# A change to a kernel

A Trainium2 kernel in raw Bass. Each change is traced through the code before it is run; then its result is given, and at the end why.

## The inputs

From the reference program:

~~~python
kernel_name = 'mk_decoder_postln_d1_seqx_r8_f287f1'
~~~

The reference program's inputs, by name, type and shape:

~~~text
x: float32 [32, 64, 128]
ctx_1024: float32 [32, 64, 128]
L0_attn_wq_sem: float32 [128, 64]
L0_attn_wk_sem: float32 [128, 64]
L0_attn_wq_geo: float32 [128, 64]
L0_attn_wk_geo: float32 [128, 64]
L0_attn_wv: float32 [128, 128]
L0_attn_wo: float32 [128, 128]
L0_attn_k_sem_null: float32 [64]
L0_attn_k_geo_null: float32 [64]
L0_attn_v_null: float32 [128]
L0_xattn_Wq: float32 [128, 128]
L0_xattn_bq: float32 [128]
L0_xattn_Wk: float32 [128, 128]
L0_xattn_bk: float32 [128]
L0_xattn_Wv: float32 [128, 128]
L0_xattn_bv: float32 [128]
L0_xattn_Wo: float32 [128, 128]
L0_xattn_bo: float32 [128]
L0_ffn_W1: float32 [8, 128, 512]
L0_ffn_b1: float32 [8, 512]
L0_ffn_W2: float32 [8, 512, 128]
L0_ffn_b2: float32 [8, 128]
L0_ffn_Wr: float32 [128, 8]
L0_ffn_br: float32 [8]
~~~

## The kernel

This version passes the check below. Parts that the changes do not touch are left out, as marked.

~~~python
from contextlib import ExitStack
import numpy as np
import concourse.bass as bass
from concourse import mybir
ALU = mybir.AluOpType
ACT = mybir.ActivationFunctionType
AX = mybir.AxisListType
F32 = mybir.dt.float32
BF16 = mybir.dt.bfloat16
I32 = mybir.dt.int32
U32 = mybir.dt.uint32
P = 128
B, T, D = 32, 64, 128
H, HD = 16, 8
E, F = 8, 512
NT = B * T // P
BPT = P // T
EPS = 1e-5
STRIPS, HPS = 4, 4
FC = F // P
SLOTS = (NT * P + E * (P - 1)) // P
# ... lines 22 to 27 stand in the diff
          ("band", 128), ("batch_ind", 2), ("rev8", 8), ("thresholds", 16), ("before8", 64),
          ("slot_j", SLOTS), ("minus_half", 16), ("causal", T), ("earlier", P)]
COL, _at = {}, 0
for _n, _w in CONSTS:
# ... lines 32 to 34 left out
class Tile:
    def __init__(self, c, i=None, U=1):
        self.c, self.i, self.U = c, i, U
        self.n = c if i is None else i * U + c
    def __add__(self, k):
        return Tile(self.c + k, self.i, self.U)
    def ring(self, size):
        return self.c % size
    def turn(self, size):
        return self.c // size if self.i is None else self.i * (self.U // size) + self.c // size
def run_steps(eng, step, total, U, tail):
    looped = (total - tail) // U
    with eng.Fori(0, looped) as i:
        for c in range(U):
            step(Tile(c, i, U), False)
    for n in range(looped * U, total):
        step(Tile(n), True)
def decoder_layer(nc, a, out):
    with ExitStack() as ctx:
        def sb(name, shape, dt=F32):
            return ctx.enter_context(nc.sbuf_tensor(name, shape, dt))
# ... lines 56 to 58 left out
        ps = ctx.enter_context(nc.psum_tensor("ps", [P, 8, 512], F32))
        consts = sb("consts", [P, NCONST])
        cb = sb("cb", [P, 128 + 512 + 128 + 128], BF16)
        wqk, wv, wo = sb("wqk", [P, 384]), sb("wv", [P, P]), sb("wo", [P, P])
# ... lines 63 to 67 left out
        b1_bc, b2_bc = sb("b1_bc", [P, E * F]), sb("b2_bc", [P, E * D])
        x_all, ctx_all = sb("x_all", [P, NT, D]), sb("ctx_all", [P, NT, D])
        pad_row = sb("pad_row", [P, ROW])
        token_ids = sb("token_ids", [P, NT], I32)
        def const(name, parts=P):
            lo, hi = COL[name]
            return consts[0:parts, lo:hi]
        ident = const("ident")
# ... lines 76 to 85 stand in the diff
        probsT, nullT = sb("probsT", [P, 2, 8, P]), sb("nullT", [16, 2, P])
        rden, attnT = sb("rden", [P, 2, P]), sb("attnT", [P, 2, P])
        y_all, y2_all = sb("y_all", [P, NT, D]), sb("y2_all", [P, NT, D])
        stats, mv, mv2 = sb("stats", [P, NT, 6]), sb("mv", [P, NT]), sb("mv2", [P, NT])
# ... lines 90 to 98 left out
        rows = sb("rows", [P, NT, ROW])
        lg, lmax, lex = sb("lg", [P, NT, E]), sb("lmax", [P, NT]), sb("lex", [P, NT, E])
        lsum, eqr, first, onehot = sb("lsum", [P, NT]), sb("eqr", [P, NT, E]), sb("first", [P, NT]), sb("onehot", [P, NT, E], BF16)
        slot_f, slot_a, slots = sb("slot_f", [P, NT, E]), sb("slot_a", [P, NT]), sb("slots", [P, NT], U32)
        cnt, over, ntile = sb("cnt", [P, E]), sb("over", [P, E, 16]), sb("ntile", [P, E])
# ... lines 104 to 118 stand in the diff
            circ_ready ctx_in_ready x1b_ready ctxT_done ctxT_ready mix_done y2_ready y2_stats y2_all_ready
# ... lines 120 to 174 stand in the diff
            nc.gpsimd.memset(v_pad[:, :, :], 0.0).then_inc(S["pads_zero"], 1)
            pool.dma_start(ctx_all[:, :, :], a["ctx"].rearrange("(t p) d -> p t d", p=P)).then_inc(S["ctx_all_in"], 16)
            pool.dma_start(xattn_w[:, :, :], a["xattn_w"]).then_inc(S["weights_in"], 16)
            pool.dma_start(bo_bc[:, :], a["bo"].partition_broadcast(P)).then_inc(S["weights_in"], 16)
            pool.dma_start(wr[:, :], a["wr"]).then_inc(S["weights_in"], 16)
            pool.dma_start(br_bc[:, :], a["br"].partition_broadcast(P)).then_inc(S["weights_in"], 16)
            pool.dma_start(token_ids[:, :], a["token_ids"]).then_inc(S["ids_in"], 16)
            pool.dma_start(pad_row[:, :], a["pad_row"].partition_broadcast(P)).then_inc(S["pad_row_in"], 16)
            pool.wait_ge(S["pad_row_in"], 16)
            pool.dma_start(rows_dram.rearrange("(j p) r -> p j r", p=P),
                           pad_row[:, :].unsqueeze(1).to_broadcast([P, SLOTS, ROW])).then_inc(S["slots_empty"], 16)
            pool.dma_start(w1[:, :], a["w1"]).then_inc(S["ffn_in"], 16)
            pool.dma_start(w2[:, :], a["w2"]).then_inc(S["ffn_in"], 16)
            pool.dma_start(b1_bc[:, :], a["b1"].partition_broadcast(P)).then_inc(S["ffn_in"], 16)
# ... lines 189 to 205 stand in the diff
            inverse_std(0, "eps_ready", "rstd_ready")
            pool.wait_ge(S["ctx_all_in"], 16)
            pool.wait_ge(S["x1_ready"], NT)
            pool.wait_ge(S["bvo_ready"], 1)
            def mix_inputs(t, _):
                r = t.ring(2)
                if t.i is not None and t.c >= 2 or t.i is None and t.c >= 2:
                    turn = count_first(pool, t.n - 1)
                    pool.wait_ge(S["y2_ready"], turn)
                nc.gpsimd.tensor_copy(ctx_in[:, r, :], ctx_all[:, bass.ds(t.n, 1), :].squeeze(1)).then_inc(S["ctx_in_ready"], 1)
                nc.gpsimd.tensor_tensor(x1b[:, r, :], y_all[:, bass.ds(t.n, 1), :].squeeze(1), bvo[:, :], ALU.add).then_inc(S["x1b_ready"], 1)
# ... lines 217 to 222 left out
            def keep_rows(t, _):
                turn = count_first(pool, t.n + 1)
                pool.wait_ge(S["x2_ready"], turn)
                nc.gpsimd.tensor_copy(rows[:, bass.ds(t.n, 1), 0:D].squeeze(1), x2_in[:, t.ring(2), :]).then_inc(S["rows_ready"], 1)
            run_steps(pool, keep_rows, NT, 2, 0)
            pool.wait_ge(S["slots_ready"], 1)
            pool.wait_ge(S["gate_ready"], 1)
            pool.wait_ge(S["rows_ready"], NT)
            pool.wait_ge(S["slots_empty"], 16)
            for t in range(NT):
                pool.indirect_dma_start(out=rows_dram, out_offset=bass.IndirectOffsetOnAxis(ap=slots[:, t:t + 1], axis=0),
# ... lines 234 to 257 stand in the diff
                nc.tensor.transpose(qkT_ps[:, 0:128], roped[:, r, 0:128], ident)
# ... lines 259 to 305 stand in the diff
                for ab in range(2):
                    for s in range(STRIPS):
# ... lines 308 to 315 stand in the diff
            project(Tile(0))
            turn_qk(Tile(0))
# ... lines 318 to 337 stand in the diff
            for t in range(NT):
                last = nc.tensor.matmul(sums_ps[:, BPT * t:BPT * (t + 1)], ctx_all[:, t, :], const("batch_ind"), start=True, stop=True)
            last.then_inc(S["sums_k"], 1)
# ... lines 341 to 344 left out
            for t in range(NT):
                last = nc.tensor.matmul(sums_ps[:, B + BPT * t:B + BPT * (t + 1)], y_all[:, t, :], const("batch_ind"), start=True, stop=True)
            last.then_inc(S["sums_ready"], 1)
# ... lines 348 to 351 left out
            nc.tensor.matmul(ps[0:B, 3, 0:8], sqk[:, 2, :], const("chan8"), start=True, stop=True).then_inc(S["mean_done"], 1)
# ... lines 353 to 391 left out
            def router_step(t, static):
# ... lines 393 to 395 left out
                nc.tensor.matmul(lg_ps[:, bass.ds(t.n * E, E)], x2T[:, t.ring(2), :], wr[:, :], start=True, stop=True).then_inc(S["logits_done"], 1)
# ... lines 397 to 400 left out
            nc.tensor.matmul(ps[:, 1, 0:128], tri_b, oh, start=True, stop=False, skip_group_check=True)
            for s in range(1, NT):
                nc.tensor.matmul(ps[:, 1, E * s:128], ones_b, oh[:, 0:128 - E * s], start=False, stop=(s == NT - 1), skip_group_check=True)
            for t in range(NT):
                last = nc.tensor.matmul(ps[:, 2, 0:E], ones_b, oh[:, E * t:E * (t + 1)], start=(t == 0), stop=(t == NT - 1))
            last.then_inc(S["ranks_done"], 1)
            def gxT_ps(r):
                return ps[:, 4 + r, 0:P]
# ... lines 409 to 416 stand in the diff
                pe.wait_ge(S["gxT_ready"], t.n + 1)
                if t.i is not None or t.c >= 2:
                    pe.wait_ge(S["hid_ready"], t.n - 1)
                nc.tensor.matmul(ps[:, r, :], gxT[:, r, :], w1[:, bass.ds(e * F, F)], start=True, stop=True).then_inc(S["up_done"], 1)
            def turn_hidden(t):
                r = t.ring(2)
                pe.wait_ge(S["gel_ready"], t.n + 1)
                for c in range(FC):
                    last = nc.tensor.transpose(ps[:, 2 + r, c * P:(c + 1) * P], gel[:, r, c * P:(c + 1) * P], ident)
                last.then_inc(S["gelT_done"], 1)
            def down(t, static):
                r = t.ring(2)
                e = pe.value_load(e_i[0:1, bass.ds(t.n, 1)], min_val=0, max_val=E - 1)
                pe.wait_ge(S["gelT_ready"], t.n + 1)
                if not static or t.c >= 2:
                    pe.wait_ge(S["z_a"], t.n - 1)
                for c in range(FC):
                    last = nc.tensor.matmul(y_ps(r), gelT[:, r, c * P:(c + 1) * P], w2[:, bass.ds(e * (FC * D) + c * D, D)],
                                            start=(c == 0), stop=(c == FC - 1))
                last.then_inc(S["down_done"], 1)
            pe.wait_ge(S["e_ready"], 1)
            pe.wait_ge(S["ffn_in"], 64)
# ... lines 439 to 491 stand in the diff
                act.wait_ge(S["ctxT_done"], t.n + 1)
                copy(ctxT[:, t.ring(2), :], ps[:, 4 + t.ring(2), 0:128]).then_inc(S["ctxT_ready"], 1)
            run_steps(act, take_ctx, NT, 2, 0)
            def take_x2(t, _):
                act.wait_ge(S["x2T_done"], t.n + 1)
                copy(x2T[:, t.ring(2), :], ps[:, 4 + t.ring(2), 0:128]).then_inc(S["x2T_ready"], 1)
            run_steps(act, take_x2, NT, 2, 0)
            act.wait_ge(S["ld_ready"], 1)
            nc.scalar.activation(lex[:, :, :], lg[:, :, :], ACT.Exp).then_inc(S["lex_ready"], 1)
            def take_rows(t):
                act.wait_ge(S["gxT_done"], t.n + 1)
                copy(gxT[:, t.ring(2), :], ps[:, 4 + t.ring(2), 0:P]).then_inc(S["gxT_ready"], 1)
            def gelu(t):
                r = t.ring(2)
                act.wait_ge(S["hid_ready"], t.n + 1)
                nc.scalar.activation(gel[:, r, :], hid[:, r, :], ACT.Gelu).then_inc(S["gel_ready"], 1)
            def take_hidden(t):
                r = t.ring(2)
                act.wait_ge(S["gelT_done"], t.n + 1)
# ... lines 511 to 524 stand in the diff
            route_step = [0]
            def chained(ins, name="route"):
                route_step[0] += 1
                ins.then_inc(S["route"], 1)
                dve.wait_ge(S["route"], route_step[0])
            def rope(t):
                r = t.ring(2)
                dve.wait_ge(S["proj_done"], t.n + 1)
                main = proj_ps[:, 0:256].rearrange("p (h c) -> p h c", c=HD)
# ... lines 534 to 564 stand in the diff
                v.reciprocal(rden[:, r, :], den_ps).then_inc(S["attn_r"], 1)
# ... lines 566 to 578 stand in the diff
            v.tensor_copy(mask_b.rearrange("p (h k) -> p h k", k=T), const("causal").unsqueeze(1).to_broadcast([P, 8, T]))
            v.tensor_copy(tri_b, const("earlier"))
            v.memset(ones_b, 1.0).then_inc(S["bf16_ready"], 1)
            v.tensor_scalar(knull[:, :], const("head16"), cols[:, 0:1], None, ALU.mult).then_inc(S["knull_ready"], 1)
# ... lines 583 to 603 stand in the diff
                chained(v.tensor_tensor(mean[:, :], even, odd, ALU.add))
                chained(v.tensor_scalar(mean[:, :], mean[:, :], 0.5, None, ALU.mult))
                chained(v.tensor_tensor(var_eps[:, k, :], m2e, m2o, ALU.add))
                chained(v.tensor_tensor(mean_gap[:, :], mean_gap[:, :], mean_gap[:, :], ALU.mult))
                chained(v.tensor_scalar(var_eps[:, k, :], var_eps[:, k, :], 1.0 / D, EPS, ALU.mult, ALU.add))
                v.scalar_tensor_tensor(var_eps[:, k, :], mean_gap[:, :], 0.25, var_eps[:, k, :], ALU.mult, ALU.add).then_inc(S[done], 1)
            def normed(k, mean_var, source, target, ready, done):
                dve.wait_ge(S[ready], 1)
                def one(t, _):
                    target_ap = target(t)
                    v.tensor_scalar(target_ap, source[:, bass.ds(t.n, 1), :].squeeze(1), mean_var[:, bass.ds(t.n, 1)],
                                    rstd[:, k, bass.ds(t.n, 1)], ALU.subtract, ALU.mult).then_inc(S[done], 1)
                return one
            dve.wait_ge(S["y_all_ready"], NT)
# ... lines 618 to 662 left out
            def mix_step(t, static):
# ... lines 664 to 670 left out
                turn = count_first(dve, t.n + 1)
# ... lines 672 to 722 left out
            v.tensor_tensor(slot_f[:, :, :], slot_f[:, :, :], onehot[:, :, :], ALU.mult).then_inc(S["slot2"], 1)
            dve.wait_ge(S["slot2"], 1)
            v.tensor_reduce(slot_a[:, :], slot_f[:, :, :], AX.X, ALU.add).then_inc(S["slot3"], 1)
            dve.wait_ge(S["slot3"], 1)
            v.tensor_copy(slots[:, :], slot_a[:, :]).then_inc(S["slots_ready"], 1)
            v.tensor_tensor(ge[:, :, :], const("slot_j").unsqueeze(2).to_broadcast([P, SLOTS, E]),
                            end_t[:, :].unsqueeze(1).to_broadcast([P, SLOTS, E]), ALU.is_ge).then_inc(S["ge_ready"], 1)
            dve.wait_ge(S["ge_ready"], 1)
            v.tensor_reduce(e_f[:, :], ge[:, :, :], AX.X, ALU.add).then_inc(S["ef_ready"], 1)
            dve.wait_ge(S["ef_ready"], 1)
            v.tensor_scalar(e_i[:, :], e_f[:, :], float(E - 1), None, ALU.min).then_inc(S["e_ready"], 1)
            def add_b1(t):
                r = t.ring(2)
# ... lines 736 to 751 stand in the diff
                turn = count_first(dve, t.n + 1)
                dve.wait_ge(S["z_st"], turn)
# ... lines 754 to 780 stand in the diff
    p = np.arange(P)
    c["ident"] = np.eye(P)
    ang = (p % T).astype(np.float32)[:, None] * (1.0 / 10000.0 ** (np.arange(0, 4, 2, dtype=np.float32) / 4)).astype(np.float32)[None]
    cos, sin = np.cos(ang), np.sin(ang)
    c["cos8"] = np.concatenate([cos, cos, np.ones((P, 4))], 1)
    c["sin4"] = np.concatenate([-sin, sin], 1)
    c["strip"] = (p[:, None] // 32 == np.arange(STRIPS)[None])
# ... lines 788 to 810 left out
def value_rows():
    r = np.arange(P)
    s, ab, half, d = r // 32, r // 16 % 2, r // 8 % 2, r % 8
# ... lines 814 to 831 left out
        "wqk": np.concatenate([headed(g[L + "wq_geo"], g[L + "wq_sem"]), headed(g[L + "wk_geo"], g[L + "wk_sem"]),
                               swapped(g[L + "wq_geo"]), swapped(g[L + "wk_geo"])], 1),
# ... lines 834 to 848 left out
~~~

## The check

Each version is built for the chip and then run in the instruction-level simulator with its race detector on. The run must end, and the outputs must be finite and agree with the reference within bounds. A version can fail by a data race, a semaphore race, a deadlock, NaN or inf, wrong values, a read of memory that it has not written, or a refusal by the build. The simulator fills memory that was never written with NaN and refuses most reads of bytes that still belong to an earlier tile.

## Change 1, to the kernel above

~~~diff
--- before.py
+++ after.py
@@ -22,6 +22,7 @@
 ROW = D + 2
 NO_TOKEN = 1 << 20
 SCALE = 0.5
+RING = 6
 VW = P + 16
 CONSTS = [("ident", 128), ("cos8", 8), ("sin4", 4), ("strip", 4), ("strip_head", 4), ("head16", 16), ("row_head", 128),
           ("den_ones", 64), ("chan8", 8), ("batch_rows", 128), ("batch_tile", 128), ("tap_of", 64),
@@ -76,10 +77,10 @@
         ident_b, mask_b, tri_b, ones_b = cb[:, 0:128], cb[:, 128:640], cb[:, 640:768], cb[:, 768:896]
         knull, vnull = sb("knull", [P, H]), sb("vnull", [16, P])
         bv_bc, wvo, bvo = sb("bv_bc", [P, P]), sb("wvo", [P, P]), sb("bvo", [P, P])
-        xT = sb("xT", [P, 2, P])
+        xT = sb("xT", [P, 4, P])
         roped, rope_b = sb("roped", [P, 2, 256]), sb("rope_b", [P, 2, 128])
         qkT, q_strips, k4 = sb("qkT", [P, 2, 2 * P]), sb("q_strips", [P, 2, STRIPS, P]), sb("k4", [P, 2, BPT, HPS, T])
-        v_pad = sb("v_pad", [P, 2, 4 * VW])
+        v_pad = sb("v_pad", [P, 4, 4 * VW])
         null_s = sb("null_s", [P, 2, H])
         row_max, row_max2 = sb("row_max", [P, 2, H]), sb("row_max2", [P, 2, H])
         probs = sb("probs", [P, 2, H * T + H])
@@ -104,15 +105,16 @@
         tmp64, start_t, end_t = sb("tmp64", [P, E, E]), sb("start_t", [P, E]), sb("end_t", [P, E])
         ge = sb("ge", [P, SLOTS, E])
         e_f, e_i = sb("e_f", [P, SLOTS]), sb("e_i", [P, SLOTS], I32)
-        g_rows = sb("g_rows", [P, 4, ROW])
+        g_rows = sb("g_rows", [P, RING, ROW])
+        z_token = sb("z_token", [P, RING, 1], I32)
         gxT, hid, gel, gelT = sb("gxT", [P, 2, P]), sb("hid", [P, 2, F]), sb("gel", [P, 2, F]), sb("gelT", [P, 2, F])
         z, z_stats, z_mv, z_rstd = sb("z", [P, 2, D]), sb("z_stats", [P, 2, 6]), sb("z_mv", [P, 2, 2]), sb("z_rstd", [P, 2, 2])
-        z_out = sb("z_out", [P, 4, D])
+        z_out = sb("z_out", [P, RING, D])
         S = {name: sem(name) for name in """
-            consts_in weights_in attn_in x_in0 x_in1 x_all_in ctx_all_in ffn_in ids_in pad_row_in
+            consts_in weights_in attn_in x_in0 x_in1 x_in2 x_in3 x_all_in ctx_all_in ffn_in ids_in pad_row_in
             bf16_ready slots_empty pads_zero knull_ready vnull_ready bv_ready wvo_ready bvo_done bvo_ready
-            proj_done rope_a rope_b_done rope_done v_done qkT_ready null_taken q_ready k4_ready v_ready
-            scores_done null_done max_a max_done null_sub scores_used exp_done probsT_done probsT_a probsT_b null_ready
+            proj_done rope_b_done rope_done v_done qkT_ready null_taken q_ready k4_ready v_ready
+            null_done null_sub exp0 exp1 scored0 scored1 used0 used1 max_a0 max_a1 max0 max1 probsT_done probsT_ready null_ready
             attn_done attn_r attn_ready wo_done wo_used y_ready y_stats y_all_ready
             eps_ready rstd_ready x1_ready sums_k sums_ready sumT_k_ready sumT_ready sqk_done sk_ready sq_ready prod_ready
             mean_done m_max m_sub m_exp m_sum m_rec w_ready wt_ready wtok_done wtok_ready wtaps wperm_ready
@@ -120,55 +122,54 @@
             eps2_ready rstd2_ready x2_ready rows_ready x2T_done x2T_ready logits_done
             lg_ready lmax_ready ld_ready lex_ready lsum_ready gate_ready eq_ready eqr_ready first_ready onehot_ready
             ranks_done slot1 slot2 slot3 slots_ready cnt_ready route scattered
-            ge_ready ef_ready e_ready gathered0 gathered1 gathered2 gathered3 gxT_done gxT_ready up_done hid_ready gel_ready
-            gelT_done gelT_ready down_done z_a z_b z_st z_agg z_eps z_rs z_ready row_used out_st0 out_st1 out_st2 out_st3
+            ge_ready ef_ready e_ready gathered0 gathered1 gathered2 gathered3 gathered4 gathered5 token_taken gxT_done gxT_ready up_done hid_ready gel_ready
+            gelT_done gelT_ready down_done z_a z_b z_st z_agg z_eps z_rs z_ready row_used out_st0 out_st1 out_st2 out_st3 out_st4 out_st5
         """.split()}
-        x_in = [S["x_in0"], S["x_in1"]]
+        x_in = [S[f"x_in{r}"] for r in range(4)]
         def count_first(eng, *values):
             values = [v if isinstance(v, int) else eng.to_reg(v) for v in values]
             eng.wait_ge(S["consts_in"], 16)
             return values if len(values) > 1 else values[0]
-        gathered = [S[f"gathered{r}"] for r in range(4)]
-        stored = [S[f"out_st{r}"] for r in range(4)]
-        def scores_ps(r):
-            return ps[:, 2 * r:2 * r + 2, :].rearrange("p a b -> p (a b)")
-        probsT_ps = ps[:, 4:6, :].rearrange("p a b -> p (a b)")
-        attn_ps, den_ps, wo_ps = ps[:, 6, 0:128], ps[:, 6, 128:256], ps[:, 6, 256:384]
-        nullT_ps = ps[0:16, 6, 256:384]
-        proj_ps, qkT_ps, v_ps, null_ps = ps[:, 7, 0:384], ps[:, 7, 0:256], ps[:, 7, 256:512], ps[:, 7, 0:H]
+        scored, used, max_a, maxed, exped = ([S[f"{k}{half}"] for half in range(2)] for k in ("scored", "used", "max_a", "max", "exp"))
+        gathered = [S[f"gathered{r}"] for r in range(RING)]
+        stored = [S[f"out_st{r}"] for r in range(RING)]
+        scores_ps = [ps[:, half, :].rearrange("p (h k) -> p h k", k=T) for half in range(2)]
+        nullT_ps, null_ps, wo_ps = ps[0:16, 2, 0:P], ps[:, 3, 0:H], ps[:, 3, 128:256]
+        probsT_ps = [ps[:, 4 + half, :] for half in range(2)]
+        attn_ps, den_ps = ps[:, 6, 0:128], ps[:, 6, 128:256]
+        proj_ps, qkT_ps, v_ps = ps[:, 7, 0:384], ps[:, 7, 0:256], ps[:, 7, 256:512]
         block = ctx.enter_context(nc.Block())
         @block.sync
         def _(sp):
             sp.dma_start(wqk[:, :], a["wqk"]).then_inc(S["attn_in"], 16)
             sp.dma_start(consts[:, :], a["consts"]).then_inc(S["consts_in"], 16)
             def load_x(t):
-                if t.i is not None or t.c >= 2:
-                    sp.wait_ge(S["v_done"], t.n - 1)
-                sp.dma_start(xT[:, t.ring(2), :], a["xT"][:, bass.ds(t.n * P, P)]).then_inc(x_in[t.ring(2)], 16)
-            load_x(Tile(0))
-            load_x(Tile(1))
+                if t.i is not None or t.c >= 4:
+                    sp.wait_ge(S["v_done"], t.n - 3)
+                sp.dma_start(xT[:, t.ring(4), :], a["xT"][:, bass.ds(t.n * P, P)]).then_inc(x_in[t.ring(4)], 16)
+            for n in range(4):
+                load_x(Tile(n))
             sp.dma_start(wv[:, :], a["wv"]).then_inc(S["attn_in"], 16)
             sp.dma_start(cols[:, :], a["cols"]).then_inc(S["attn_in"], 16)
             sp.dma_start(vnull_bc[:, :], a["v_null"].partition_broadcast(16)).then_inc(S["attn_in"], 16)
             sp.dma_start(wo[:, :], a["wo"]).then_inc(S["attn_in"], 16)
             sp.dma_start(x_all[:, :, :], a["x"].rearrange("(t p) d -> p t d", p=P)).then_inc(S["x_all_in"], 16)
-            with sp.Fori(0, NT // 2 - 1) as i:
-                load_x(Tile(2, i, 2))
-                load_x(Tile(3, i, 2))
+            with sp.Fori(0, NT // 4 - 1) as i:
+                for c in range(4, 8):
+                    load_x(Tile(c, i, 4))
             def load_rows(t, static):
-                r = t.ring(4)
-                if not static or t.c >= 4:
-                    sp.wait_ge(S["row_used"], t.n - 3)
-                    sp.wait_ge(stored[r], t.turn(4) * 16)
+                r = t.ring(RING)
+                if not static or t.c >= RING:
+                    sp.wait_ge(S["token_taken"], t.n - (RING - 1))
                 sp.dma_start(g_rows[:, r, :], rows_dram[bass.ds(t.n * P, P), :]).then_inc(gathered[r], 16)
             sp.wait_ge(S["scattered"], 16 * NT)
-            for n in range(4):
+            for n in range(RING):
                 load_rows(Tile(n), True)
-            n0 = (SLOTS - 4) // 4
+            n0 = (SLOTS - RING) // RING
             with sp.Fori(0, n0) as i:
-                for c in range(4, 8):
-                    load_rows(Tile(c, i, 4), False)
-            for n in range(4 + 4 * n0, SLOTS):
+                for c in range(RING, 2 * RING):
+                    load_rows(Tile(c, i, RING), False)
+            for n in range(RING + RING * n0, SLOTS):
                 load_rows(Tile(n), True)
         @block.gpsimd
         def _(pool):
@@ -189,17 +190,32 @@
             pool.dma_start(b2_bc[:, :], a["b2"].partition_broadcast(P)).then_inc(S["ffn_in"], 16)
             pool.wait_ge(S["ids_in"], 16)
             nc.gpsimd.tensor_copy(rows[:, :, D + 1:D + 2].bitcast(I32).squeeze(2), token_ids[:, :])
-            def q_blocks(t):
+            def rope_add(t):
+                turn = count_first(pool, t.n + 1)
+                pool.wait_ge(S["rope_b_done"], turn)
+                r = t.ring(2)
+                ra = roped[:, r, :].rearrange("p (h c) -> p h c", c=HD)[:, :, 0:4]
+                nc.gpsimd.tensor_tensor(ra, ra, rope_b[:, r, :].rearrange("p (h c) -> p h c", c=4), ALU.add).then_inc(S["rope_done"], 1)
+            def qk_blocks(t):
                 turn = count_first(pool, t.n + 1)
                 pool.wait_ge(S["qkT_ready"], turn)
                 r = t.ring(2)
                 nc.gpsimd.tensor_tensor(q_strips[:, r, :, :], qkT[:, r, 0:P].unsqueeze(1).to_broadcast([P, STRIPS, P]),
-                                        const("strip").unsqueeze(2).to_broadcast([P, STRIPS, P]), ALU.mult).then_inc(S["q_ready"], 1)
+                                        const("strip").unsqueeze(2).to_broadcast([P, STRIPS, P]), ALU.mult)
                 src = qkT[:, r, P:2 * P].rearrange("p (b k) -> p b k", b=BPT).unsqueeze(2).to_broadcast([P, BPT, HPS, T])
                 m = const("strip_head").unsqueeze(1).unsqueeze(3).to_broadcast([P, BPT, HPS, T])
                 nc.gpsimd.tensor_tensor(k4[:, r, :, :, :], src, m, ALU.mult).then_inc(S["k4_ready"], 1)
             pool.wait_ge(S["pads_zero"], 1)
-            run_steps(pool, lambda t, _: q_blocks(t), NT, 2, 0)
+            rope_add(Tile(0))
+            qk_blocks(Tile(0))
+            rope_add(Tile(1))
+            qk_blocks(Tile(1))
+            rope_add(Tile(2))
+            def attn_step(t, static):
+                qk_blocks(t + 2)
+                if not static or t.c + 3 < NT:
+                    rope_add(t + 3)
+            run_steps(pool, attn_step, NT - 2, 4, 2)
             def inverse_std(k, ready, done):
                 pool.wait_ge(S[ready], 1)
                 nc.gpsimd.tensor_tensor(rstd[:, k, :], var_eps[:, k, :], const("minus_half"), ALU.pow).then_inc(S[done], 1)
@@ -234,24 +250,36 @@
                                         in_=rows[:, t, :], in_offset=None, bounds_check=SLOTS * P - 1,
                                         oob_is_err=False).then_inc(S["scattered"], 16)
             def finish_tile(t, static):
-                r, q = t.ring(2), t.ring(4)
+                r, q = t.ring(2), t.ring(RING)
                 pool.wait_ge(S["z_eps"], t.n + 1)
                 nc.gpsimd.tensor_tensor(z_rstd[:, r, 1:2], z_rstd[:, r, 0:1], const("minus_half")[:, 0:1], ALU.pow).then_inc(S["z_rs"], 1)
+                turn, lap = count_first(pool, t.n + 1, t.turn(RING) * 16)
+                pool.wait_ge(S["z_rs"], turn)
+                if not static or t.c >= RING:
+                    pool.wait_ge(stored[q], lap)
+                nc.gpsimd.tensor_scalar(z_out[:, q, :], z[:, r, :], z_mv[:, r, 0:1], z_rstd[:, r, 1:2], ALU.subtract, ALU.mult).then_inc(S["z_ready"], 1)
                 turn = count_first(pool, t.n + 1)
                 pool.wait_ge(S["z_ready"], turn)
-                pool.indirect_dma_start(out=out, out_offset=bass.IndirectOffsetOnAxis(ap=g_rows[:, q, D + 1:D + 2].bitcast(U32), axis=0),
+                pool.indirect_dma_start(out=out, out_offset=bass.IndirectOffsetOnAxis(ap=z_token[:, q, :].bitcast(U32), axis=0),
                                         in_=z_out[:, q, :], in_offset=None, bounds_check=NT * P - 1,
                                         oob_is_err=False).then_inc(stored[q], 16)
-            run_steps(pool, lambda t, _: finish_tile(t, _), SLOTS, 4, 0)
-            for r in range(4):
-                pool.wait_ge(stored[r], 16 * ((SLOTS - 1 - r) // 4 + 1))
+            for n in range(RING):
+                finish_tile(Tile(n), True)
+            n0 = (SLOTS - RING) // RING
+            with pool.Fori(0, n0) as i:
+                for c in range(RING, 2 * RING):
+                    finish_tile(Tile(c, i, RING), False)
+            for n in range(RING + RING * n0, SLOTS):
+                finish_tile(Tile(n), True)
+            for r in range(RING):
+                pool.wait_ge(stored[r], 16 * ((SLOTS - 1 - r) // RING + 1))
         @block.tensor
         def _(pe):
             def project(t):
-                pe.wait_ge(x_in[t.ring(2)], (t.turn(2) + 1) * 16)
+                pe.wait_ge(x_in[t.ring(4)], (t.turn(4) + 1) * 16)
                 if t.i is not None or t.c >= 1:
-                    pe.wait_ge(S["null_taken"], t.n)
-                nc.tensor.matmul(proj_ps, xT[:, t.ring(2), :], wqk[:, :], start=True, stop=True).then_inc(S["proj_done"], 1)
+                    pe.wait_ge(S["v_ready"], t.n)
+                nc.tensor.matmul(proj_ps, xT[:, t.ring(4), :], wqk[:, :], start=True, stop=True).then_inc(S["proj_done"], 1)
             def turn_qk(t):
                 r = t.ring(2)
                 pe.wait_ge(S["rope_done"], t.n + 1)
@@ -259,47 +287,47 @@
                 nc.tensor.transpose(qkT_ps[:, 128:256], roped[:, r, 128:256], ident)
                 for b in range(BPT):
                     for half in range(2):
-                        last = nc.tensor.matmul(v_ps[64 * half:64 * half + 64, b * P:(b + 1) * P], xT[:, r, b * T:(b + 1) * T],
+                        last = nc.tensor.matmul(v_ps[64 * half:64 * half + 64, b * P:(b + 1) * P], xT[:, t.ring(4), b * T:(b + 1) * T],
                                                 wv[:, :], start=True, stop=True)
                 last.then_inc(S["v_done"], 1)
             def scores(t):
                 r = t.ring(2)
-                pe.wait_ge(S["q_ready"], t.n + 1)
                 pe.wait_ge(S["k4_ready"], t.n + 1)
-                if t.i is not None or t.c >= 2:
-                    pe.wait_ge(S["scores_used"], t.n - 1)
-                pe.wait_ge(S["v_ready"], t.n + 1)
+                if t.i is not None or t.c >= 3:
+                    pe.wait_ge(S["wo_used"], t.n - 2)
                 nc.tensor.matmul(null_ps, qkT[:, r, 0:P], knull[:, :], start=True, stop=True).then_inc(S["null_done"], 1)
-                sc = scores_ps(r)
-                for bank in range(2):
-                    nc.tensor.matmul(sc[:, 512 * bank:512 * bank + 512], ident_b, mask_b, start=True, stop=False, skip_group_check=True)
-                for s in range(STRIPS):
-                    for b in range(BPT):
-                        last = nc.tensor.matmul(sc[b * T:(b + 1) * T, 256 * s:256 * s + 256], q_strips[:, r, s, b * T:(b + 1) * T],
-                                         k4[:, r, b, :, :], start=False, stop=True, skip_group_check=True)
-                last.then_inc(S["scores_done"], 1)
+                for half in range(2):
+                    if t.i is not None or t.c >= 1:
+                        pe.wait_ge(used[half], t.n)
+                    nc.tensor.matmul(ps[:, half, :], ident_b, mask_b, start=True, stop=False, skip_group_check=True)
+                    for s in range(2):
+                        for b in range(BPT):
+                            last = nc.tensor.matmul(ps[b * T:(b + 1) * T, half, 256 * s:256 * s + 256],
+                                                    q_strips[:, r, 2 * half + s, b * T:(b + 1) * T],
+                                                    k4[:, r, b, :, :], start=False, stop=True, skip_group_check=True)
+                    last.then_inc(scored[half], 1)
             def turn_probs(t):
                 r = t.ring(2)
-                pe.wait_ge(S["exp_done"], t.n + 1)
                 if t.i is not None or t.c >= 1:
-                    pe.wait_ge(S["wo_used"], t.n)
-                    pe.wait_ge(S["probsT_a"], t.n)
-                    pe.wait_ge(S["probsT_b"], t.n)
-                for c in range(8):
-                    nc.tensor.transpose(probsT_ps[:, c * P:(c + 1) * P], probs[:, r, c * P:(c + 1) * P], ident)
+                    pe.wait_ge(S["null_ready"], t.n)
+                for half in range(2):
+                    pe.wait_ge(exped[half], t.n + 1)
+                    for c in range(4 * half, 4 * half + 4):
+                        nc.tensor.transpose(probsT_ps[half][:, (c % 4) * P:(c % 4 + 1) * P], probs[:, r, c * P:(c + 1) * P], ident)
                 nc.tensor.transpose(nullT_ps, probs[:, r, H * T:H * T + H], ident).then_inc(S["probsT_done"], 1)
             def mix_values(t):
                 r = t.ring(2)
                 pe.wait_ge(S["null_ready"], t.n + 1)
-                pe.wait_ge(S["probsT_a"], t.n + 1)
-                pe.wait_ge(S["probsT_b"], t.n + 1)
+                pe.wait_ge(S["probsT_ready"], t.n + 1)
                 pe.wait_ge(S["v_ready"], t.n + 1)
+                if t.i is not None or t.c >= 1:
+                    pe.wait_ge(S["attn_ready"], t.n)
                 nc.tensor.matmul(attn_ps, vnull[:, :], nullT[:, r, :], start=True, stop=False, skip_group_check=True)
                 for ab in range(2):
                     for b in range(BPT):
                         for s in range(STRIPS):
                             at = 2 * VW * b + P * ab + 32 * s
-                            nc.tensor.matmul(attn_ps[32 * s:32 * s + 32, b * T:(b + 1) * T], v_pad[:, r, at:at + 32],
+                            nc.tensor.matmul(attn_ps[32 * s:32 * s + 32, b * T:(b + 1) * T], v_pad[:, t.ring(4), at:at + 32],
                                              probsT[:, r, 4 * ab + s, b * T:(b + 1) * T], start=False, stop=(ab == 1),
                                              skip_group_check=True)
                 nc.tensor.matmul(den_ps, const("row_head", 16), nullT[:, r, :], start=True, stop=False, skip_group_check=True)
@@ -308,8 +336,10 @@
                         last = nc.tensor.matmul(den_ps[32 * s:32 * s + 32, :], const("den_ones")[:, 32 * ab:32 * ab + 32],
                                                 probsT[:, r, 4 * ab + s, :], start=False, stop=(ab == 1), skip_group_check=True)
                 last.then_inc(S["attn_done"], 1)
-            def project_out(t):
+            def project_out(t, null_too):
                 pe.wait_ge(S["attn_ready"], t.n + 1)
+                if null_too:
+                    pe.wait_ge(S["null_taken"], t.n + 3)
                 nc.tensor.matmul(wo_ps, attnT[:, t.ring(2), :], wo[:, :], start=True, stop=True).then_inc(S["wo_done"], 1)
             pe.wait_ge(S["attn_in"], 16 * 5)
             pe.wait_ge(S["consts_in"], 16)
@@ -318,20 +348,29 @@
             pe.wait_ge(S["bf16_ready"], 1)
             pe.wait_ge(S["knull_ready"], 1)
             pe.wait_ge(S["vnull_ready"], 1)
-            scores(Tile(0))
             project(Tile(1))
             turn_qk(Tile(1))
+            scores(Tile(0))
+            project(Tile(2))
             def attn_step(t, static):
+                turn_probs(t)
+                if not static or t.c + 2 < NT:
+                    turn_qk(t + 2)
                 if not static or t.c + 1 < NT:
                     scores(t + 1)
-                turn_probs(t)
-                if not static or t.c + 2 < NT:
-                    project(t + 2)
+                if not static or t.c + 3 < NT:
+                    project(t + 3)
+                if not static or t.c >= 1:
+                    project_out(t + -1, not static or t.c + 1 < NT)
                 mix_values(t)
-                if not static or t.c + 2 < NT:
-                    turn_qk(t + 2)
-                project_out(t)
-            run_steps(pe, attn_step, NT, 2, 2)
+            for n in range(4):
+                attn_step(Tile(n), True)
+            with pe.Fori(0, (NT - 8) // 4) as i:
+                for c in range(4, 8):
+                    attn_step(Tile(c, i, 4), False)
+            for n in range(NT - 4, NT):
+                attn_step(Tile(n), True)
+            project_out(Tile(NT - 1), False)
             sums_ps = ps[:, 0, 0:2 * B]
             pe.wait_ge(S["ctx_all_in"], 16)
             pe.wait_ge(S["weights_in"], 64)
@@ -409,8 +448,8 @@
             def y_ps(r):
                 return ps[:, 6 + r, 0:D]
             def turn_rows(t):
-                pe.wait_ge(gathered[t.ring(4)], (t.turn(4) + 1) * 16)
-                nc.tensor.transpose(gxT_ps(t.ring(2)), g_rows[:, t.ring(4), 0:D], ident).then_inc(S["gxT_done"], 1)
+                pe.wait_ge(gathered[t.ring(RING)], (t.turn(RING) + 1) * 16)
+                nc.tensor.transpose(gxT_ps(t.ring(2)), g_rows[:, t.ring(RING), 0:D], ident).then_inc(S["gxT_done"], 1)
             def up(t):
                 r = t.ring(2)
                 e = pe.value_load(e_i[0:1, bass.ds(t.n, 1)], min_val=0, max_val=E - 1)
@@ -439,53 +478,58 @@
             turn_rows(Tile(0))
             turn_rows(Tile(1))
             up(Tile(0))
+            turn_rows(Tile(2))
             up(Tile(1))
             def expert_step(t, static):
                 turn_hidden(t)
                 if not static or t.c + 2 < SLOTS:
-                    turn_rows(t + 2)
                     up(t + 2)
+                if not static or t.c + 3 < SLOTS:
+                    turn_rows(t + 3)
                 down(t, static)
             expert_step(Tile(0), True)
             expert_step(Tile(1), True)
-            n0 = (SLOTS - 4) // 4
+            n0 = (SLOTS - 2 - 3) // RING
             with pe.Fori(0, n0) as i:
-                for c in range(2, 6):
-                    expert_step(Tile(c, i, 4), False)
-            for n in range(2 + 4 * n0, SLOTS):
+                for c in range(2, 2 + RING):
+                    expert_step(Tile(c, i, RING), False)
+            for n in range(2 + RING * n0, SLOTS):
                 expert_step(Tile(n), True)
         @block.scalar
         def _(act):
             def copy(o, i):
                 return nc.scalar.activation(o, i, ACT.Copy)
             def take_probsT(t):
+                r = t.ring(2)
                 act.wait_ge(S["probsT_done"], t.n + 1)
-                copy(probsT[:, t.ring(2), 0:4, :].rearrange("p a b -> p (a b)"), probsT_ps[:, 0:512]).then_inc(S["probsT_a"], 1)
+                copy(probsT[:, r, 0:4, :].rearrange("p a b -> p (a b)"), probsT_ps[0])
+                copy(probsT[:, r, 4:8, :].rearrange("p a b -> p (a b)"), probsT_ps[1]).then_inc(S["probsT_ready"], 1)
             def take_qv(t):
                 r = t.ring(2)
                 act.wait_ge(S["v_done"], t.n + 1)
                 copy(qkT[:, r, :], qkT_ps).then_inc(S["qkT_ready"], 1)
                 for half in range(2):
                     rows_h = slice(64 * half, 64 * half + 64)
-                    dst = v_pad[rows_h, r, :].rearrange("p (g w) -> p g w", w=VW)[:, :, 0:P].rearrange("p g (s c) -> p g s c", c=32)
+                    dst = v_pad[rows_h, t.ring(4), :].rearrange("p (g w) -> p g w", w=VW)[:, :, 0:P].rearrange("p g (s c) -> p g s c", c=32)
                     src = v_ps[rows_h, :].rearrange("p (g s c) -> p g s c", g=4, s=4)
                     last = copy(dst[:, :, :, 8 * half:8 * half + 8], src[:, :, :, 8 * half:8 * half + 8])
                 last.then_inc(S["v_ready"], 1)
             def exponent(t):
-                act.wait_ge(S["null_sub"], t.n + 1)
-                act.wait_ge(S["scores_used"], t.n + 1)
-                nc.scalar.activation(probs[:, t.ring(2), :], probs[:, t.ring(2), :], ACT.Exp, scale=SCALE).then_inc(S["exp_done"], 1)
+                r = t.ring(2)
+                for half, cols_h in enumerate((slice(0, 512), slice(512, H * T + H))):
+                    act.wait_ge(used[half], t.n + 1)
+                    nc.scalar.activation(probs[:, r, cols_h], probs[:, r, cols_h], ACT.Exp, scale=SCALE).then_inc(exped[half], 1)
             act.wait_ge(S["pads_zero"], 1)
             take_qv(Tile(0))
             take_qv(Tile(1))
             exponent(Tile(0))
             def attn_step(t, static):
                 take_probsT(t)
+                if not static or t.c + 2 < NT:
+                    take_qv(t + 2)
                 if not static or t.c + 1 < NT:
                     exponent(t + 1)
-                if not static or t.c + 2 < NT:
-                    take_qv(t + 2)
-            run_steps(act, attn_step, NT, 2, 2)
+            run_steps(act, attn_step, NT, 4, 4)
             act.wait_ge(S["m_sub"], 1)
             nc.scalar.activation(wsm[:, 1, :], wsm[:, 0, :], ACT.Exp).then_inc(S["m_exp"], 1)
             def take_ctx(t, _):
@@ -511,14 +555,15 @@
                 copy(gelT[:, r, :], ps[:, 2 + r, :]).then_inc(S["gelT_ready"], 1)
             take_rows(Tile(0))
             take_rows(Tile(1))
+            take_rows(Tile(2))
             gelu(Tile(0))
             def expert_step(t, static):
                 take_hidden(t)
-                if not static or t.c + 2 < SLOTS:
-                    take_rows(t + 2)
                 if not static or t.c + 1 < SLOTS:
                     gelu(t + 1)
-            run_steps(act, expert_step, SLOTS, 4, 2)
+                if not static or t.c + 3 < SLOTS:
+                    take_rows(t + 3)
+            run_steps(act, expert_step, SLOTS, RING, 3)
         @block.vector
         def _(dve):
             v = nc.vector
@@ -534,31 +579,28 @@
                 swapped = proj_ps[:, 256:384].rearrange("p (h c) -> p h c", c=4)
                 ra = roped[:, r, :].rearrange("p (h c) -> p h c", c=HD)
                 rb = rope_b[:, r, :].rearrange("p (h c) -> p h c", c=4)
-                v.tensor_tensor(ra, main, const("cos8").unsqueeze(1).to_broadcast([P, 2 * H, HD]), ALU.mult).then_inc(S["rope_a"], 1)
+                v.tensor_tensor(ra, main, const("cos8").unsqueeze(1).to_broadcast([P, 2 * H, HD]), ALU.mult)
                 v.tensor_tensor(rb, swapped, const("sin4").unsqueeze(1).to_broadcast([P, 2 * H, 4]), ALU.mult).then_inc(S["rope_b_done"], 1)
-                dve.wait_ge(S["rope_a"], t.n + 1)
-                dve.wait_ge(S["rope_b_done"], t.n + 1)
-                v.tensor_tensor(ra[:, :, 0:4], ra[:, :, 0:4], rb, ALU.add).then_inc(S["rope_done"], 1)
-            def maximum(t):
-                r = t.ring(2)
+            def take_null(t):
                 dve.wait_ge(S["null_done"], t.n + 1)
-                v.tensor_copy(null_s[:, r, :], null_ps).then_inc(S["null_taken"], 1)
-                dve.wait_ge(S["scores_done"], t.n + 1)
-                v.tensor_reduce(row_max[:, r, :], scores_ps(r).rearrange("p (h k) -> p h k", k=T), AX.X, ALU.max).then_inc(S["max_a"], 1)
-                dve.wait_ge(S["max_a"], t.n + 1)
-                dve.wait_ge(S["null_taken"], t.n + 1)
-                v.tensor_tensor(row_max2[:, r, :], row_max[:, r, :], null_s[:, r, :], ALU.max).then_inc(S["max_done"], 1)
-            def subtract(t):
-                r = t.ring(2)
-                dve.wait_ge(S["max_done"], t.n + 1)
-                v.tensor_tensor(probs[:, r, H * T:H * T + H], null_s[:, r, :], row_max2[:, r, :], ALU.subtract).then_inc(S["null_sub"], 1)
-                v.tensor_tensor(probs[:, r, 0:H * T].rearrange("p (h k) -> p h k", k=T), scores_ps(r).rearrange("p (h k) -> p h k", k=T),
-                                row_max2[:, r, :].unsqueeze(2).to_broadcast([P, H, T]), ALU.subtract).then_inc(S["scores_used"], 1)
-            def take_probsT(t):
-                r = t.ring(2)
+                v.tensor_copy(null_s[:, t.ring(2), :], null_ps).then_inc(S["null_taken"], 1)
+            def subtract_max(t):
+                r = t.ring(2)
+                for half in range(2):
+                    heads = slice(8 * half, 8 * half + 8)
+                    dve.wait_ge(scored[half], t.n + 1)
+                    v.tensor_reduce(row_max[:, r, heads], scores_ps[half], AX.X, ALU.max).then_inc(max_a[half], 1)
+                    dve.wait_ge(max_a[half], t.n + 1)
+                    dve.wait_ge(S["null_taken"], t.n + 1)
+                    v.tensor_tensor(row_max2[:, r, heads], row_max[:, r, heads], null_s[:, r, heads], ALU.max).then_inc(maxed[half], 1)
+                    dve.wait_ge(maxed[half], t.n + 1)
+                    if half == 1:
+                        v.tensor_tensor(probs[:, r, H * T:H * T + H], null_s[:, r, :], row_max2[:, r, :], ALU.subtract)
+                    v.tensor_tensor(probs[:, r, 512 * half:512 * half + 512].rearrange("p (h k) -> p h k", k=T), scores_ps[half],
+                                    row_max2[:, r, heads].unsqueeze(2).to_broadcast([P, 8, T]), ALU.subtract).then_inc(used[half], 1)
+            def take_nullT(t):
                 dve.wait_ge(S["probsT_done"], t.n + 1)
-                v.tensor_copy(nullT[:, r, :], nullT_ps).then_inc(S["null_ready"], 1)
-                v.tensor_copy(probsT[:, r, 4:8, :].rearrange("p a b -> p (a b)"), probsT_ps[:, 512:1024]).then_inc(S["probsT_b"], 1)
+                v.tensor_copy(nullT[:, t.ring(2), :], nullT_ps).then_inc(S["null_ready"], 1)
             def normalize(t):
                 r = t.ring(2)
                 dve.wait_ge(S["attn_done"], t.n + 1)
@@ -566,13 +608,13 @@
                 dve.wait_ge(S["attn_r"], t.n + 1)
                 v.tensor_tensor(attnT[:, r, :], attn_ps, rden[:, r, :], ALU.mult).then_inc(S["attn_ready"], 1)
             def residual(t):
-                r = t.ring(2)
                 y = y_all[:, bass.ds(t.n, 1), :].squeeze(1)
                 dve.wait_ge(S["wo_done"], t.n + 1)
                 v.tensor_tensor(y, wo_ps, x_all[:, bass.ds(t.n, 1), :].squeeze(1), ALU.add).then_inc(S["wo_used"], 1)
+            def statistics(t):
                 turn = count_first(dve, t.n + 1)
                 dve.wait_ge(S["wo_used"], turn)
-                v.bn_stats(stats[:, bass.ds(t.n, 1), :].squeeze(1), y).then_inc(S["y_all_ready"], 1)
+                v.bn_stats(stats[:, bass.ds(t.n, 1), :].squeeze(1), y_all[:, bass.ds(t.n, 1), :].squeeze(1)).then_inc(S["y_all_ready"], 1)
             dve.wait_ge(S["consts_in"], 16)
             dve.wait_ge(S["attn_in"], 80)
             v.tensor_copy(ident_b, ident)
@@ -583,21 +625,34 @@
             v.tensor_tensor(vnull[:, :], const("row_head", 16), vnull_bc[:, :], ALU.mult).then_inc(S["vnull_ready"], 1)
             v.tensor_scalar(bv_bc[:, :], ident, 0.0, cols[:, 3:4], ALU.mult, ALU.add).then_inc(S["bv_ready"], 1)
             rope(Tile(0))
-            maximum(Tile(0))
             rope(Tile(1))
-            subtract(Tile(0))
+            take_null(Tile(0))
+            subtract_max(Tile(0))
+            rope(Tile(2))
             dve.wait_ge(S["x_all_in"], 16)
             def attn_step(t, static):
+                take_nullT(t)
+                if not static or t.c >= 1:
+                    normalize(t + -1)
                 if not static or t.c + 1 < NT:
-                    maximum(t + 1)
-                take_probsT(t)
-                if not static or t.c + 1 < NT:
-                    subtract(t + 1)
-                if not static or t.c + 2 < NT:
-                    rope(t + 2)
-                normalize(t)
-                residual(t)
-            run_steps(dve, attn_step, NT, 2, 2)
+                    take_null(t + 1)
+                    subtract_max(t + 1)
+                if not static or t.c >= 1:
+                    residual(t + -1)
+                if not static or t.c + 3 < NT:
+                    rope(t + 3)
+                if not static or t.c >= 1:
+                    statistics(t + -1)
+            for n in range(4):
+                attn_step(Tile(n), True)
+            with dve.Fori(0, (NT - 8) // 4) as i:
+                for c in range(4, 8):
+                    attn_step(Tile(c, i, 4), False)
+            for n in range(NT - 4, NT):
+                attn_step(Tile(n), True)
+            normalize(Tile(NT - 1))
+            residual(Tile(NT - 1))
+            statistics(Tile(NT - 1))
             def mean_and_variance(k, st, mean, done):
                 even, m2e, odd, m2o = (st[:, :, j:j + 1].squeeze(2) for j in (1, 2, 4, 5))
                 chained(v.tensor_tensor(mean_gap[:, :], even, odd, ALU.subtract))
@@ -736,16 +791,21 @@
                 e = dve.value_load(e_i[0:1, bass.ds(t.n, 1)], min_val=0, max_val=E - 1)
                 dve.wait_ge(S["up_done"], t.n + 1)
                 v.tensor_tensor(hid[:, r, :], ps[:, r, :], b1_bc[:, bass.ds(e * F, F)], ALU.add).then_inc(S["hid_ready"], 1)
-            def finish(t, static):
-                r, q = t.ring(2), t.ring(4)
+            def combine(t, static):
+                r, q = t.ring(2), t.ring(RING)
                 e = dve.value_load(e_i[0:1, bass.ds(t.n, 1)], min_val=0, max_val=E - 1)
-                dve.wait_ge(gathered[q], (t.turn(4) + 1) * 16)
-                if not static or t.c >= 4:
-                    dve.wait_ge(stored[q], t.turn(4) * 16)
+                if not static or t.c >= RING:
+                    dve.wait_ge(stored[q], t.turn(RING) * 16)
+                if not static or t.c >= 2:
+                    dve.wait_ge(S["z_ready"], t.n - 1)
                 dve.wait_ge(S["down_done"], t.n + 1)
                 v.tensor_tensor(z[:, r, :], ps[:, 6 + r, 0:D], b2_bc[:, bass.ds(e * D, D)], ALU.add).then_inc(S["z_a"], 1)
                 dve.wait_ge(S["z_a"], t.n + 1)
+                dve.wait_ge(gathered[q], (t.turn(RING) + 1) * 16)
                 v.scalar_tensor_tensor(z[:, r, :], z[:, r, :], g_rows[:, q, D:D + 1], g_rows[:, q, 0:D], ALU.mult, ALU.add).then_inc(S["row_used"], 1)
+                v.tensor_copy(z_token[:, q, :], g_rows[:, q, D + 1:D + 2].bitcast(I32)).then_inc(S["token_taken"], 1)
+            def z_statistics(t):
+                r = t.ring(2)
                 turn = count_first(dve, t.n + 1)
                 dve.wait_ge(S["row_used"], turn)
                 v.bn_stats(z_stats[:, r, :], z[:, r, :]).then_inc(S["z_st"], 1)
@@ -754,27 +814,22 @@
                 v.bn_aggr(z_mv[:, r, :], z_stats[:, r, :]).then_inc(S["z_agg"], 1)
                 dve.wait_ge(S["z_agg"], t.n + 1)
                 v.tensor_scalar(z_rstd[:, r, 0:1], z_mv[:, r, 1:2], EPS, None, ALU.add).then_inc(S["z_eps"], 1)
-            def norm_out(t):
-                r, q = t.ring(2), t.ring(4)
-                dve.wait_ge(S["z_rs"], t.n + 1)
-                v.tensor_scalar(z_out[:, q, :], z[:, r, :], z_mv[:, r, 0:1], z_rstd[:, r, 1:2], ALU.subtract, ALU.mult).then_inc(S["z_ready"], 1)
             dve.wait_ge(S["e_ready"], 1)
             dve.wait_ge(S["ffn_in"], 64)
             add_b1(Tile(0))
             add_b1(Tile(1))
             def expert_step(t, static):
-                q = t.ring(4)
                 if not static or t.c + 2 < SLOTS:
                     add_b1(t + 2)
-                finish(t, static)
-                norm_out(t)
-            for n in range(4):
+                combine(t, static)
+                z_statistics(t)
+            for n in range(RING):
                 expert_step(Tile(n), True)
-            n0 = (SLOTS - 4 - 2) // 4
+            n0 = (SLOTS - RING - 2) // RING
             with dve.Fori(0, n0) as i:
-                for c in range(4, 8):
-                    expert_step(Tile(c, i, 4), False)
-            for n in range(4 + 4 * n0, SLOTS):
+                for c in range(RING, 2 * RING):
+                    expert_step(Tile(c, i, RING), False)
+            for n in range(RING + RING * n0, SLOTS):
                 expert_step(Tile(n), True)
 def shape_constants():
     c = {}
~~~

### Trace

1. The diff, in order.
- Header: `RING = 6` is added. `xT` and `v_pad` go from 2 to 4 slots; `g_rows` and `z_out` go from 4 to 6. `z_token` [P,6,1] I32 is new.
- Semaphores: `x_in2/3`, the per-half `scored/used/max_a/max/exp`, `probsT_ready`, `token_taken`, `gathered4/5` and `out_st4/5` come in.
- PSUM: scores in banks 0-1, nullT in 2, null and wo in 3, probsT in 4-5, attn and den in 6, proj/qkT/v in 7.
- SP: x ring of 4, row ring of 6, waits on `token_taken`.
- Pool: takes `rope_add` and the final normalisation into `z_out`.
- PE, ACT, DVE: attention pipeline reordered, with `project_out` one tile late. The expert loop turns rows three ahead.

2. Loop counts. SLOTS = (2048+1016)//128 = 23.
- SP and Pool: n0 = 17//6 = 2, so 0-5, 6-17, then 18-22.
- DVE: n0 = 15//6 = 2, same split.
- PE: n0 = 18//6 = 3, so 2-19 looped, where `turn_rows(t + 3)` reaches 22; then 20-22.
- ACT: (23-3)//6 = 3, so 0-17 looped, `take_rows` up to 20; tiles 18 and 19 give 21 and 22.
- Attention, NT=16: PE and DVE 0-3, 4-11, 12-15, with `t + 3` at most 14 inside the loop. Pool covers 0-11 and 12-13, so `qk_blocks` ends at 15. SP loads 4-15 in 3 trips.

No tile is missed or doubled.

3. `xT` slot t%4: `load_x` waits for `v_done` >= t-3, meaning tile t-4 was read by `turn_qk`, its last reader. Its matmuls follow `project(t-4)` on PE, where matmuls complete in program order. Closed.

4. Bank 7. `project(t)` waits for `v_ready` >= t, after ACT read qkT and v of t-1. DVE's read of proj t-1 lies behind `rope_done`, which `turn_qk(t-1)` waited for. `turn_qk(t)` overwrites proj after `rope_done` >= t+1; Pool increments that only after `rope_b_done`, which follows both DVE reads in DVE's FIFO.

5. Is `roped` (2 slots) overwritten early by `rope(t+3)`? It waits for `proj_done` >= t+4. `project(t+3)` waited for `v_ready` >= t+3, hence `turn_qk(t+2)`, later than `turn_qk(t+1)` and than `rope_add(t+1)`. No.

6. `qkT`, `q_strips`, `k4` (2 slots). ACT's `take_qv(t+2)` needs `v_done` >= t+3 from PE step t, and `scores(t)` ran in step t-1. `scores(t)` had waited for `k4_ready` >= t+1, so Pool had read `qkT`. The dropped `q_ready` stood for the strips; each Q7 core finishes its strips share before its k4 share, so the k4 increment covers both. Writing `v_pad` slot (t+2)%4 meets the reader `mix_values(t-2)`, two PE steps back; the pads are zeroed in all four slots by the full memset.

7. Bank 3 holds both null and wo: can PE write while DVE reads?
- `scores(n)` waits for `wo_used` >= n-2. At PE step n-1 the last issued project_out is n-3, so that read is finished. For n=2, step 1 puts `scores(2)` before `project_out(0)`; n=3 waits for 1.
- Overwriting null: `scores(1)` follows `turn_probs(0)`, which needs `exped` 1, behind `take_null(0)`. Later tiles are the same.
- `project_out(t-1)` waits for `null_taken` >= t+2, which is null tile t+1, just written.
- Step 15 has no `scores(16)`. `project_out(14)` waits for `attn_ready` >= 15, and `normalize(14)` follows `residual(13)` on DVE. `project_out(15)` likewise follows `residual(14)`.

Bank 3 is safe through the loop.

8. Banks 0 and 1: each half waits for `used[half]` >= t before its mask matmul with `start=True`, and each bank has one group plus its accumulations. Heads: strip 2*half+s lands at 256*s, so half 0 has heads 0-7, matching `heads`.

9. `probs`: `subtract_max(t+1)` comes after `take_nullT(t)`, whose `probsT_done` >= t+1 follows transposes of t-1. The null columns 1024-1039 are subtracted in half 1, when both halves of `row_max2` have been waited for; exp of 512:1040 waits for `used[1]`, which follows the null subtraction. Row maxima are consumed only behind `max_a` and `maxed`.

10. Banks 4-5: `turn_probs(t)` has no direct wait for ACT's read of t-1. `mix_values(t-1)` in the prior PE step waited for `probsT_ready` >= t. Bank 2 is covered by `null_ready` >= t, bank 6 by `attn_ready` >= t in `mix_values`.

11. Deadlock, middle trip t=5. PE `turn_probs(5)` needs exp 5 (ACT step 4) from DVE step 4. `turn_qk(7)` needs rope_add 7, from DVE `rope(7)` at the end of step 4, behind `residual(3)`, which needs PE `project_out(3)` in step 4. `scores(6)` needs `wo_used` 4 and k4 6; both come earlier. `project(8)` needs `take_qv(7)`, which ACT runs before `exponent(6)`. `project_out(4)` needs `normalize(4)` and null 6 in DVE step 5, fed by `scores(6)`. `mix_values(5)` needs `normalize(4)`. No cycle. First and last trips drop terms only.

12. `gxT` has 2 slots but rows are three ahead. `take_rows(t+3)` overwrites tile t+1; `gelu(t+1)` just before it waited for `hid_ready` >= t+2, after `up(t+1)`. In the prologue `take_rows(2)` waits for `gxT_done` 3, and PE issued `up(0)` before that transpose. PSUM 4+r: `up(t+2)` waits for `gxT_ready` >= t+3 before `turn_rows(t+3)`. `hid` slot for t+2: PE's `turn_hidden(t)` had waited for gelu t before `up(t+2)`. Safe.

13. `g_rows` reload waits for `token_taken` >= t-5, tile t-6 copied. The multiply-add precedes that copy in DVE's FIFO, and PE's transpose precedes `down_done`. `z_token[q]` and `z_out[q]` are rewritten after `stored[q]` reaches 16*turn: at tile 6, 16; at tile 18, 48. The next increment is issued only after both waits, so there is no ambiguous semaphore. Pool reads `z_token` behind `z_eps`, later on DVE than the copy.

14. `z`, `z_mv`, `z_rstd` (2 slots): `combine(t)` waits for `z_ready` >= t-1, Pool's last read of tile t-2. Pool waits on `z_rs` between its pow and its use. Pool's operands are all SBUF. The token copy is I32; ids and 1<<20 are below 2^24, so it is exact even through fp32.

15. Space: growth is 1024+4608+1040+24+1024 = 7720 bytes; the total cannot be formed because declarations are left out. Also left out are PE lines 341-344 after the attention loop; whether they write bank 3 before the last residual has read it cannot be seen.

16. Weighing: no printed line leaves an access unordered or a wait unmet. The riskiest new sharing is bank 3 between null and wo, closed by `pe.wait_ge(S["wo_used"], t.n - 2)` and `pe.wait_ge(S["null_taken"], t.n + 3)`. The remaining risk is in the unseen tail and space. The forecast is a pass.

Verdict before the run: it passes the check (chance of passing: 82 in 100).

### Result

The version passed the check.

## Why change 1 passed

A near version deadlocked:

~~~text
DeadlockException: Deadlock detected!
simulate(): machine quiescent with 47 timeline(s) still parked — deadlock:
  core 0 I-2513: parked on SemWait { wait: SyncWait { sync_type: semaphore, id: 136, ant_name: Some("used0"), wait_mode: sem_ge_reg, wait_value: None, wait_reg: Some("Activation_tmp_2491") }, receive_overhead_ns: 8 }
  core 0 I-268: parked on SemWait { wait: SyncWait { sync_type: semaphore, id: 122, ant_name: Some("rope_b_done"), wait_mode: sem_ge_reg, wait_value: None, wait_reg: Some("Pool_tmp_264") }, receive_overhead_ns: 35 }
[cut]
~~~

From that version to this one:

~~~diff
--- before.py
+++ after.py
@@ -294,6 +294,6 @@
                 r = t.ring(2)
                 pe.wait_ge(S["k4_ready"], t.n + 1)
-                if t.i is not None or t.c >= 2:
-                    pe.wait_ge(S["wo_used"], t.n - 1)
+                if t.i is not None or t.c >= 3:
+                    pe.wait_ge(S["wo_used"], t.n - 2)
                 nc.tensor.matmul(null_ps, qkT[:, r, 0:P], knull[:, :], start=True, stop=True).then_inc(S["null_done"], 1)
                 for half in range(2):
~~~

Bank 3 holds both `null_ps` and `wo_ps`, so `scores` must wait until DVE has read the previous output projection. It must not wait for one that PE has yet to issue.

In `attn_step` on PE, `scores(t + 1)` comes before `project_out(t + -1, ...)`. When `scores(n)` runs, the last projection issued is that of tile n-3, so `wo_used` can reach n-2 at most. `pe.wait_ge(S["wo_used"], t.n - 2)` asks for exactly that, from tile 3 on.

The near version asked for `t.n - 1` from tile 2 on. `scores(2)`, in PE step 1, then needs `wo_used` >= 1. That increment comes from `residual(0)`, which waits for `project_out(0)`, later in the same PE step. PE therefore waits on itself.

The message fits. By the code, ACT is likely in `exponent(Tile 2)`, parked on `used0`, because those scores never arrive. DVE stops in `take_null` for tile 2 and never reaches `rope` of tile 4, so Pool's `rope_add` of that tile is likely the wait parked on `rope_b_done`.

The rule comes from the code, and the message confirms the hang: a wait on an in-order queue cannot need work issued behind it.

The trace in hindsight. The forecast was right. Step 7 decided it: it sets `wo_used` >= n-2 against the last projection issued, n-3, and notes that `scores(2)` stands before `project_out(0)`. That is the edge on which the near version hung. Step 11 adds a middle trip without a cycle, with `scores(6)` needing `wo_used` 4, supplied by `residual(3)`.

The loop splits, the 23 slots, the stored values 16 and 48, and the 7720 bytes all recount.

Step 15 left two doubts on left-out lines. The build and run settle the space. The simulator's pass also shows no reported conflict in bank 3 after the attention loop, though it settles nothing about the chip.

To carry over. When a producer is moved later in an engine's step, recount every wait placed before it on that queue: the value asked for must not exceed what the already issued producers can give, and must still cover the last reader of the shared PSUM bank.
